# A change to a kernel

A Trainium2 kernel in raw Bass. Each change is traced through the code before it is run; then its result is given, and at the end why.

## The inputs

From the reference program:

~~~python
kernel_name = 'mk_hybrid_d1_jaxref_r8_379b2b'
~~~

The reference program's inputs, by name, type and shape:

~~~text
L0_attn_a_x: float32 [4, 512, 128]
L0_attn_a_Wq: float32 [128, 128]
L0_attn_a_Wk: float32 [128, 128]
L0_attn_a_Wv: float32 [128, 128]
L0_attn_a_Wo: float32 [128, 128]
L0_attn_a_bo: float32 [128]
L0_attn_b_A: float32 [256, 16]
L0_attn_b_Bm: float32 [256, 16]
L0_attn_b_Cm: float32 [16, 256]
L0_attn_b_Dv: float32 [256]
L0_attn_b_W_dt: float32 [256, 1]
L0_attn_b_conv_w: float32 [256, 1, 3]
L0_attn_b_W_in: float32 [512, 128]
L0_attn_b_W_out: float32 [128, 256]
L0_ffn_Wg: float32 [8, 128]
L0_ffn_bg: float32 [8]
L0_ffn_bias: float32 [8]
L0_ffn_W1: float32 [8, 512, 128]
L0_ffn_b1: float32 [8, 512]
L0_ffn_W2: float32 [8, 128, 512]
L0_ffn_b2: float32 [8, 128]
L0_ffn_Ws1: float32 [512, 128]
L0_ffn_bs1: float32 [512]
L0_ffn_Ws2: float32 [128, 512]
L0_ffn_bs2: float32 [128]
~~~

## The kernel

This version passes the check below. Parts that the changes do not touch are left out, as marked.

~~~python
from contextlib import ExitStack
import numpy as np
import concourse.bass as bass
from concourse import mybir
ALU = mybir.AluOpType
ACT = mybir.ActivationFunctionType
AX = mybir.AxisListType
F32 = mybir.dt.float32
F16 = mybir.dt.float16
I32 = mybir.dt.int32
BF16 = mybir.dt.bfloat16
P = 128
D = 128
B = 4
L = 512
TT = L // P
H = 16
HD = D // H
W2 = 64
MAX_AT = 6 * HD
E = 8
X = E + 1
F = 512
C = F // P
N = 16
ED = 256
K = 3
STEP_AT = 32
EPS = 1e-5
NEG_ROOT = 100.0
FFNS = 2
HP = H // 2
PAIRS = B * HP
QUADS = PAIRS // 2
MAX_UNITS = ((0, 1), (2,), (3,))
PROB_UNITS = ((0,), (1,), (2, 3))
PROB_AT = (0, L, 2 * L - P)
PROBS = sum(L - P * j for j in range(TT))
OW = 32
VW = 16
Q = 4
PIECES = 8
PIECE = X * F // PIECES
PRODUCTS = [(0, 0), (1, 0), (0, 1)]
ORDER = [E] + list(range(E))
GATE_PAD = 16
FFN_LINKS = 7
SCAN_LINKS = 9
X_SCALE = 2.0 ** 12
TOP = 2.0 ** 14
EXPONENT = 0x7F800000
TINY = 2.0 ** -60
RING = 3
def ring_order():
    order = [("xn", 0), ("qk", 0), ("v", 0), ("kT", 0, 0), ("qT", 0, 0), ("kT", 0, 1), ("qT", 0, 1)]
    order += [("S", 0, u) for u in range(3)]
    for n in range(PAIRS):
        a, p = divmod(n, HP)
        after = n + 1 < PAIRS
        if after:
            order += [("S", n + 1, 0), ("S", n + 1, 1)]
        order += [("T", n, 0)]
        if after:
            order += [("S", n + 1, 2)]
        order += [("T", n, 1)]
        if n >= 2 and n % 2 == 0:
            order += [("w", n // 2 - 1)]
        order += [("T", n, 2)]
        if a >= 1 and p == 1:
            order += [("at", a - 1)]
        if a >= 1 and p == 2:
            order += [("wo", a - 1)]
        if a + 1 < B:
            order += {0: [("xn", a + 1)], 1: [("qk", a + 1), ("v", a + 1)],
                      5: [("kT", a + 1, 0), ("qT", a + 1, 0)], 6: [("kT", a + 1, 1), ("qT", a + 1, 1)]}.get(p, [])
    return order + [("w", QUADS - 1), ("at", B - 1), ("wo", B - 1)]
TURN = {unit: i for i, unit in enumerate(ring_order())}
NT = 2 * B * L // P + E - 1
ROWS = 17 * 1024
TILES_OF = B * L // P
XG, GT, HT, YT = 4, 3, 3, 4
LAG = 3
S_AT = TILES_OF
ROW_AT = S_AT + NT
BASE_AT = ROW_AT + NT
ONES_AT = BASE_AT + E
MOD_AT = ONES_AT + E
PART_AT = MOD_AT + 1
GRIDS = PART_AT + 3
BANKS = 8
def bank_order():
    order = [("wa",), ("sw",)]
    def of_shared(r, b):
        return [("su", r, b, c) for c in range(C)]
    def of_tiles(r):
        for k in range(NT + LAG):
            if k < NT:
                yield ("tr", r, k)
            if 1 <= k <= NT:
                yield ("up", r, k - 1)
            if k >= LAG:
                yield ("dn", r, k - LAG)
    for i in range(B + 1):
        if i < B:
            order += [("gx", 0, i)]
        if i >= 1:
            order += [("gr", 0, i - 1)] + of_shared(0, i - 1)
        if i < B:
            order += [("gg", 0, i)]
        if i >= 1:
            order += [("rt", 0, i - 1), ("sd", 0, i - 1), ("ba", 0, i - 1)]
    order += of_tiles(0)
    for i in range(B + 2):
        if 1 <= i <= B:
            order += [("y", i - 1, 0), ("y", i - 1, 1)]
        if i < B:
            order += [("sx", i)]
        if i >= 2:
            order += [("gr", 1, i - 2)]
        if i < B:
            order += [("dt", i), ("xs", i, 0), ("xs", i, 1), ("xc", i, 0), ("xc", i, 1)]
        if i >= 2:
            order += of_shared(1, i - 2)
        if 1 <= i <= B:
            order += [("mo", i - 1)]
        if i >= 2:
            order += [("rt", 1, i - 2), ("sd", 1, i - 2), ("ba", 1, i - 2)]
        if 1 <= i <= B:
            order += [("gx", 1, i - 1), ("gg", 1, i - 1)]
    return order + list(of_tiles(1))
AT = {unit: i for i, unit in enumerate(bank_order())}
def bank_of(unit):
    return AT[unit] % BANKS
def count_of(unit):
    return AT[unit] // BANKS + 1
def uses(r, s, of, n):
    return r * len(range(s % of, n, of)) + s // of + 1
def hybrid_block_kernel(nc, x_in, wqkv_in, wo_in, bo_in, w1_in, b1_in, w2_in, b2_in, wg_in, gate_rows_in,
                        a_in, bm_in, cm_in, dv_in, wdt_in, conv_in, win_in, win_rows_in, wout_in, b1e_in, grids_in,
                        counts_in,
                        cos_in, sin_in, ident_dram, neg_eye_in, mask_qk_in, mask_kq_in, out):
    with ExitStack() as ctx:
        def sb(name, shape, dt=F32):
            return ctx.enter_context(nc.sbuf_tensor(name, shape, dt))
        def sem(name):
            return ctx.enter_context(nc.semaphore(name))
        ps = ctx.enter_context(nc.psum_tensor("ps", [P, 8, 512], F32))
# ... lines 148 to 247 left out
        def part(t, at, shape, dt=F32):
            size = int(np.prod(shape)) * (1 if dt == F32 else 2) // (1 if dt == F32 else 4)
            names = " ".join("abcd"[:len(shape)])
            sizes = dict(zip("abcd", shape))
            flat = t[:, at:at + size]
            return (flat if dt == F32 else flat.bitcast(dt)).rearrange(f"p ({names}) -> p {names}", **sizes)
        xf = part(heads_arena, 0, [2, TT, D])
        xnT2 = part(heads_arena, 1024, [2, L])
# ... lines 256 to 287 left out
        rows_dram = nc.dram_tensor("rows_dram", [ROWS, 2 * D], F16, kind="Internal")
        y_dram = nc.dram_tensor("y_dram", [ROWS, D], F32, kind="Internal")
# ... lines 290 to 312 left out
        split_done = sem("split_done")
        q2T_made = sem("q2T_made")
        q2T_ready = sem("q2T_ready")
        pv_cleared = sem("pv_cleared")
        pv_made = sem("pv_made")
# ... lines 318 to 361 left out
        def whole(t):
            return t[:] if not isinstance(t, bass.AP) else t
        def whole_row(t):
            return t.rearrange("p e f -> p (e f)" if len(t.shape) == 3 else "p e c d -> p (e c d)")
        def piece_of(t, piece):
            return whole_row(t)[:, piece * PIECE:(piece + 1) * PIECE]
        PV_BANK = 6
        Q2_BANK = 7
        def slot_of(unit):
            return TURN[unit] % RING
        def bank(unit, k=0):
            return 2 * slot_of(unit) + k
        def filled(unit):
            return TURN[unit] // RING + 1
        def half_bank(n):
            return ps[:, Q2_BANK, (n % 2) * (L // 2):(n % 2 + 1) * (L // 2)].bitcast(BF16)
        @block.sync
        def _(sp):
# ... lines 380 to 397 left out
            def tiles(r):
                def load(s):
                    sp.wait_ge(bank_full[bank_of(("tr", r, s - XG))], count_of(("tr", r, s - XG))) if s >= XG else None
                    row = sp.value_load(tile_row[0:1, s:s + 1], min_val=0, max_val=ROWS - P)
                    sp.dma_start(xg[:, s % XG, :], rows_dram.ap()[bass.ds(row, P), :]).then_inc(xg_loaded[s % XG], 16)
                def store(s):
                    sp.wait_ge(bank_free[bank_of(("dn", r, s))], count_of(("dn", r, s)))
                    row = sp.value_load(tile_row[0:1, s:s + 1], min_val=0, max_val=ROWS - P)
                    sp.dma_start(y_dram.ap()[bass.ds(row, P), :], y_t[:, s % YT, :]).then_inc(y_stored[s % YT], 16)
# ... lines 407 to 423 left out
            def inverse_root(n):
                pool.wait_ge(var_ready, n + 1)
                nc.gpsimd.tensor_tensor(rstd[:], var_eps[:], minus_half[:], ALU.pow).then_inc(rstd_ready, 1)
# ... lines 427 to 443 left out
            def add_bias(a):
                pool.wait_ge(xna_ready, (a + 1) * TT)
                nc.gpsimd.tensor_tensor(x_all[:, a], x_all[:, a], bo[:].unsqueeze(1).broadcast_to([P, TT, D]),
                                        ALU.add).then_inc(bias_added, 1)
            steps = [0]
            def link(ins):
                steps[0] += 1
                ins.then_inc(pool_step, 1)
                pool.wait_ge(pool_step, steps[0])
            def by_head(t):
                return t.rearrange("p t (k h d) -> p t k h d", k=2, h=H)
# ... lines 455 to 462 left out
                    def all_heads(table, part):
                        x = table[:, t, :, part]
                        return x.unsqueeze(2).broadcast_to([P, 2, H, x.shape[2]])
# ... lines 466 to 472 left out
                def q_slot(n):
                    return qt[:, :, :, n * HD:(n + 1) * HD]
                def k_slot(n):
                    return k_tok[:, :, :, n * HD:(n + 1) * HD]
# ... lines 477 to 503 left out
            def next_root():
                inverse_root(norms[0])
                norms[0] += 1
# ... lines 507 to 532 left out
            def scatter(r, b):
                g = r * B + b
                pool.wait_ge(idx_ready, g + 1)
                pool.wait_ge(rows_ready, g + 1)
                for t in range(TT):
                    for k in range(2):
                        nc.gpsimd.indirect_dma_start(rows_dram.ap(), bass.IndirectOffsetOnAxis(ap=idx[:, r, b, t, k:k + 1], axis=0),
                                                     xrow[:, b % 2, t].rearrange("p k d -> p (k d)"), None).then_inc(scattered[b], 16)
            def gather(r, b):
                if b == 0:
                    for q in range(YT):
                        pool.wait_ge(y_stored[q], 16 * (r + 1) * len(range(q, NT, YT)))
                if (r, b) >= (0, 2):
                    pool.wait_ge(combined, r * B + b - 1)
                for k in range(2):
                    for t in range(TT):
                        nc.gpsimd.indirect_dma_start(yg[:, b % 2, k, t, :], None, y_dram.ap(),
                                                     bass.IndirectOffsetOnAxis(ap=idx[:, r, b, t, k:k + 1], axis=0)
                                                     ).then_inc(gathered[b % 2], 16)
            for i in range(B + 1):
                if i < B:
                    next_root()
                if i == 0:
                    bias_table()
                if i < B:
                    split_rows(0, i)
                if i >= 1:
                    scatter(0, i - 1)
            for i in range(B + 2):
                if i < B:
                    gather(0, i)
                    next_root()
                    pool.wait_ge(xsf_ready, TT * (i + 1))
                    nc.gpsimd.tensor_tensor(x_all[:, i], x_all[:, i], xsf[:, i % 2], ALU.add).then_inc(residual_ready, 1)
                if i >= 2:
                    scatter(1, i - 2)
                if 1 <= i <= B:
                    next_root()
                    split_rows(1, i - 1)
            for b in range(B):
                gather(1, b)
        @block.scalar
        def _(act):
            def take(unit):
                act.wait_ge(slot_full[slot_of(unit)], filled(unit))
                return bank(unit)
            def queries_with_max(n):
                act.wait_ge(q2T_made, n + 1)
                nc.scalar.copy(q2T[:, n % 2, :], half_bank(n)).then_inc(q2T_ready, 1)
            def exps(n, u):
                of = take(("T", n, u))
                if u == 0 and n >= 2:
                    act.wait_ge(pv_made, n - 1)
                size = sum(L - P * j for j in PROB_UNITS[u])
                nc.scalar.activation(probs[:, n % 2, :, PROB_AT[u]:PROB_AT[u] + size], ps[:, of:of + 2, 0:size],
                                     ACT.Exp).then_inc(slot_free[slot_of(("T", n, u))], 1)
            def take_weighed(g):
                act.wait_ge(pv_made, 2 * g + 2)
                nc.scalar.copy(weighed[:], ps[:, PV_BANK, :]).then_inc(weighed_ready, 1)
            def pre_tokens(a):
                of = take(("xn", a))
                nc.scalar.copy(xnT[:], ps[:, of, :]).then_inc(slot_free[slot_of(("xn", a))], 1)
            def pre_queries_keys(a):
                of = take(("qk", a))
                nc.scalar.copy(qk_sb[:].rearrange("p t d -> p (t d)"),
                               ps[:, of:of + 2, :].rearrange("p a l -> p (a l)")).then_inc(slot_free[slot_of(("qk", a))], 1)
            def pre_values(a):
                of = take(("v", a))
                nc.scalar.copy(v_tok[:, a % 2, :, :, 0:HD],
                               ps[:, of, :].rearrange("p (t h d) -> p t h d", t=TT, h=H)).then_inc(slot_free[slot_of(("v", a))], 1)
            def pre_keys(a, half):
                of = take(("kT", a, half))
                nc.scalar.copy(kT[:, a % 2, 4 * half:4 * half + 4, :].rearrange("p a l -> p (a l)"),
                               ps[:, of:of + 2, :].rearrange("p a l -> p (a l)").bitcast(BF16)
                               ).then_inc(slot_free[slot_of(("kT", a, half))], 1)
            def post_tokens(a):
                of = take(("at", a))
                nc.scalar.copy(attT[:], ps[:, of, :]).then_inc(slot_free[slot_of(("at", a))], 1)
            def take_high_weights(k, piece):
                raw, parts, scale = ((w1_raw, w1, up_scale), (w2_raw, w2, down_scale))[k]
                if k == 0 and piece == 0:
                    act.wait_ge(scales_ready, 1)
                raw, high = piece_of(raw, piece), piece_of(parts[:, 0], piece)
                nc.scalar.activation(high, raw, ACT.Identity, scale=scale[:]).then_inc(high_ready, 1)
            pre_tokens(0)
            act.wait_ge(pads_set, 5)
            pre_values(0)
            pre_keys(0, 0)
            pre_keys(0, 1)
            for n in range(PAIRS):
                a, p = divmod(n, HP)
                queries_with_max(n)
                exps(n, 0)
                if n >= 2 and n % 2 == 0:
                    take_weighed(n // 2 - 1)
                exps(n, 1)
                exps(n, 2)
                if a >= 1 and p == 1:
                    post_tokens(a - 1)
                if a + 1 < B:
                    if p == 0:
                        pre_tokens(a + 1)
                    if p == 1:
                        pre_queries_keys(a + 1)
                        pre_values(a + 1)
                    if p in (5, 6):
                        pre_keys(a + 1, p - 5)
                if 11 <= n < 27:
                    take_high_weights((n - 11) // PIECES, (n - 11) % PIECES)
            take_weighed(QUADS - 1)
            post_tokens(B - 1)
            def take2(unit):
                act.wait_ge(bank_full[bank_of(unit)], count_of(unit))
                return bank_of(unit)
            of = take2(("wa",))
            nc.scalar.copy(wa[:], ps[0:N, of, 0:1]).then_inc(bank_free[of], 1)
            of = take2(("sw",))
            nc.scalar.copy(step_w[:], ps[:, of, 0:STEP_AT + N]).then_inc(bank_free[of], 1)
            def tokens_T(r, b):
                g = r * B + b
                of = take2(("gx", r, b))
                if g >= 2:
                    act.wait_ge(x16_ready, g - 1)
                nc.scalar.copy(xnT2[:, b % 2, :], ps[:, of, :]).then_inc(bank_free[of], 1)
            def gates(r, b):
                g = r * B + b
                of = take2(("gg", r, b))
                act.wait_ge(pads_set, 6)
                if g >= 2:
                    act.wait_ge(route_ready, g - 1)
                nc.scalar.activation(score[:, b % 2, :, 0:E], ps[:, of, 0:TT * E].rearrange("p (t e) -> p t e", t=TT),
                                     ACT.Sigmoid).then_inc(bank_free[of], 1)
            def shared_hidden(r, b):
                g = r * B + b
                for c in range(C):
                    of = take2(("su", r, b, c))
                    if c == 0 and g >= 1:
                        act.wait_ge(own_low_ready, 2 * g)
                    nc.scalar.activation(hid[:, c, :], ps[:, of, :], ACT.Gelu, bias=b1[:, E * C + c:E * C + c + 1],
                                         scale=up_back[:]).then_inc(bank_free[of], 1)
                    if c % 2 == 1:
                        act.wait_ge(bank_free[of], count_of(("su", r, b, c)))
                        act.wait_ge(bank_free[bank_of(("su", r, b, c - 1))], count_of(("su", r, b, c - 1)))
                        if g >= 1:
                            before = ("sd", (g - 1) // B, (g - 1) % B)
                            act.wait_ge(bank_full[bank_of(before)], count_of(before))
                        two = slice(c - 1, c + 1)
                        nc.scalar.activation(hid16[:, 0, two], hid[:, two], ACT.Identity,
                                             scale=hid_scale[:]).then_inc(own_high_ready, 1)
            def route_T(r, b):
                g = r * B + b
                of = take2(("rt", r, b))
                if g >= 1:
                    before = ("ba", (g - 1) // B, (g - 1) % B)
                    act.wait_ge(bank_full[bank_of(before)], count_of(before))
                nc.scalar.copy(routeT[:], ps[0:X, of, :]).then_inc(bank_free[of], 1)
            def tiles(r):
                for s in range(NT):
                    n = r * NT + s
                    of = take2(("up", r, s))
                    if n >= HT:
                        act.wait_ge(low_t_ready, n - HT + 1)
                    nc.scalar.activation(hid_t[:, n % HT, :], ps[:, of, :], ACT.Gelu, scale=up_back[:]).then_inc(bank_free[of], 1)
                    act.wait_ge(bank_free[of], count_of(("up", r, s)))
                    if n >= HT:
                        before = ("dn", (n - HT) // NT, (n - HT) % NT)
                        act.wait_ge(bank_full[bank_of(before)], count_of(before))
                    nc.scalar.activation(hid16_t[:, n % HT, 0, :], hid_t[:, n % HT, :], ACT.Identity,
                                         scale=hid_scale[:]).then_inc(high_t_ready, 1)
            def scan_first(b):
                of = take2(("sx", b))
                if b >= 2:
                    act.wait_ge(bank_full[bank_of(("xc", b - 2, 1))], count_of(("xc", b - 2, 1)))
                nc.scalar.copy(xsT[:, b % 2, :], ps[:, of, :]).then_inc(bank_free[of], 1)
# ... lines 707 to 722 left out
            def scan_gates(b):
                for c in range(2):
                    act.wait_ge(bank_free[bank_of(("y", b, c))], count_of(("y", b, c)))
                    if b >= 1:
                        act.wait_ge(z_ready, 2 * (b - 1) + c + 1)
                    nc.scalar.activation(gate[:, c, :], y[:, c, :], ACT.Sigmoid).then_inc(gate_ready, 1)
# ... lines 729 to 740 left out
                    scan_first(i)
                if 1 <= i <= B:
                    scan_gates(i - 1)
                if i < B:
                    scan_projected(i)
                if i >= 2:
                    shared_hidden(1, i - 2)
                    route_T(1, i - 2)
                if 1 <= i <= B:
                    tokens_T(1, i - 1)
                    gates(1, i - 1)
            tiles(1)
        @block.tensor
        def _(pe):
            def give(unit):
                if filled(unit) > 1:
                    pe.wait_ge(slot_free[slot_of(unit)], filled(unit) - 1)
                return bank(unit)
            def read_by(unit):
                pe.wait_ge(slot_free[slot_of(unit)], filled(unit))
            def pre_tokens(a):
                to = give(("xn", a))
                for t in range(TT):
                    pe.wait_ge(xna_ready, a * TT + t + 1)
                    mm = pe.transpose(ps[:, to, t * P:(t + 1) * P], xn[:, t, :], ident[:])
                mm.then_inc(slot_full[slot_of(("xn", a))], 1)
            def pre_queries_keys(a):
                to = give(("qk", a))
                read_by(("xn", a))
                for t in range(TT):
                    o = (t % 2) * 2 * D
                    mm = pe.matmul(ps[:, to + t // 2, o:o + 2 * D], xnT[:, t * P:(t + 1) * P], wqkv[:, 0:2 * D],
                                   start=True, stop=True)
                mm.then_inc(slot_full[slot_of(("qk", a))], 1)
            def pre_values(a):
                to = give(("v", a))
                for t in range(TT):
                    mm = pe.matmul(ps[:, to, t * D:(t + 1) * D], xnT[:, t * P:(t + 1) * P],
                                   wqkv[:, 2 * D:3 * D], start=True, stop=True)
                mm.then_inc(slot_full[slot_of(("v", a))], 1)
            def pair_T(to, tok, p):
                for t in range(TT):
                    mm = pe.transpose(to[:, t * P:(t + 1) * P],
                                      tok[:, t, 2 * p:2 * p + 2, :].rearrange("p h w -> p (h w)"), ident16[:])
                return mm
            def pre_T(a, name, half):
                to = give((name, a, half))
                if name == "kT" and half == 0:
                    pe.wait_ge(roped, a + 1)
                four = ps[:, to:to + 2, :].rearrange("p a l -> p (a l)").bitcast(BF16).rearrange("p (a l) -> p a l", a=4)
                for k in range(4):
                    mm = pair_T(four[:, k, :], k_tok[:] if name == "kT" else q_tok[:, a % 2], 4 * half + k)
                mm.then_inc(slot_full[slot_of((name, a, half))], 1)
            def scores(n, u):
                a, p = divmod(n, HP)
                to = give(("S", n, u))
                if u == 0 and p % 4 == 0:
                    read_by(("kT", a, p // 4))
                    read_by(("qT", a, p // 4))
                o = 0
                for t in MAX_UNITS[u]:
                    keys = P * (t + 1)
                    for h in range(2):
                        rows = slice(W2 * h, W2 * h + MAX_AT)
                        pe.matmul(ps[:, to + h, o:o + keys], q1T[rows, a % 2, p, t * P:(t + 1) * P],
                                  kT[rows, a % 2, p, 0:keys], start=True, stop=False)
                    for r in range(2):
                        for h in range(2):
                            rows = slice(W2 * h, W2 * h + W2)
                            mm = pe.matmul(ps[:, to + h, o + keys - P:o + keys], neg_eye[rows, r, :], mask_qk[rows, r, :],
                                           start=False, stop=(r == 1))
                    o += keys
                mm.then_inc(slot_full[slot_of(("S", n, u))], 1)
            def queries_with_max(n):
                a, p = divmod(n, HP)
                pe.wait_ge(split_done, n + 1)
                pair_T(half_bank(n), q_tok[:, a % 2], p).then_inc(q2T_made, 1)
            def scores_T(n, u):
                a, p = divmod(n, HP)
                to = give(("T", n, u))
                if u == 0:
                    pe.wait_ge(q2T_ready, n + 1)
                o = 0
                for j in PROB_UNITS[u]:
                    size = L - P * j
                    for h in range(2):
                        rows = slice(W2 * h, W2 * h + MAX_AT + 2)
                        pe.matmul(ps[:, to + h, o:o + size], kT[rows, a % 2, p, j * P:(j + 1) * P],
                                  q2T[rows, n % 2, j * P:L], start=True, stop=False)
                    for r in range(2):
                        for h in range(2):
                            rows = slice(W2 * h, W2 * h + W2)
                            mm = pe.matmul(ps[:, to + h, o:o + P], neg_eye[rows, r, :], mask_kq[rows, r, :],
                                           start=False, stop=(r == 1))
                    o += size
                mm.then_inc(slot_full[slot_of(("T", n, u))], 1)
            def weigh_values(n):
                a, p = divmod(n, HP)
                if p == 0:
                    read_by(("v", a))
                if n == 0:
                    pe.wait_ge(pv_cleared, 1)
                if n >= 2 and n % 2 == 0:
                    pe.wait_ge(weighed_ready, n // 2)
                read_by(("T", n, 2))
                for u in range(3):
                    at = PROB_AT[u]
                    for j in PROB_UNITS[u]:
                        size = L - P * j
                        for h in range(2):
                            quadrant = OW * (2 * (p % 2) + h)
                            mm = pe.matmul(ps[quadrant:quadrant + VW, PV_BANK, j * P:L], v_tok[:, a % 2, j, 2 * p + h, :],
                                           probs[:, n % 2, h, at:at + size], start=(j == 0), stop=(j == TT - 1))
                        at += size
                mm.then_inc(pv_made, 1)
            def weighed_T(g):
                to = give(("w", g))
                pe.wait_ge(weighed_ready, g + 1)
                for t in range(TT):
                    mm = pe.transpose(ps[:, to, t * P:(t + 1) * P], weighed[:, t * P:(t + 1) * P], ident[:])
                mm.then_inc(slot_full[slot_of(("w", g))], 1)
            def post_tokens(a):
                to = give(("at", a))
                read_by(("w", 4 * a + 3))
                for t in range(TT):
                    mm = pe.transpose(ps[:, to, t * P:(t + 1) * P], att[:, t, :], ident[:])
                mm.then_inc(slot_full[slot_of(("at", a))], 1)
            def project(a):
                to = give(("wo", a))
                read_by(("at", a))
                for t in range(TT):
                    mm = pe.matmul(ps[:, to, t * D:(t + 1) * D], attT[:, t * P:(t + 1) * P], wo[:], start=True, stop=True)
                mm.then_inc(slot_full[slot_of(("wo", a))], 1)
            pe.wait_ge(ident_in, 16)
            pre_tokens(0)
            pe.wait_ge(consts_in, 16 * len(attn_loads))
            pre_queries_keys(0)
            pre_values(0)
            pe.wait_ge(ident16_ready, 1)
            pe.wait_ge(pads_set, 6)
            for half in range(2):
                pre_T(0, "kT", half)
                pre_T(0, "qT", half)
            for u in range(3):
                scores(0, u)
            for n in range(PAIRS):
                a, p = divmod(n, HP)
                after = n + 1 < PAIRS
                if after:
                    scores(n + 1, 0)
                    scores(n + 1, 1)
                queries_with_max(n)
                if n >= 1:
                    weigh_values(n - 1)
                scores_T(n, 0)
                if after:
                    scores(n + 1, 2)
                scores_T(n, 1)
                if n >= 2 and n % 2 == 0:
                    weighed_T(n // 2 - 1)
                scores_T(n, 2)
                if a >= 1 and p == 1:
                    post_tokens(a - 1)
                if a >= 1 and p == 2:
                    project(a - 1)
                if a + 1 < B:
                    if p == 0:
                        pre_tokens(a + 1)
                    if p == 1:
                        pre_queries_keys(a + 1)
                        pre_values(a + 1)
                    if p in (5, 6):
                        pre_T(a + 1, "kT", p - 5)
                        pre_T(a + 1, "qT", p - 5)
            weigh_values(PAIRS - 1)
            weighed_T(QUADS - 1)
            post_tokens(B - 1)
            project(B - 1)
            read_by(("wo", B - 1))
            pe.wait_ge(scan_in, 16 * len(scan_loads))
            pe.wait_ge(ffn_in, 16 * len(ffn_loads))
            pe.wait_ge(low_ready, 2 * PIECES)
            given = [0]
            def give2(unit):
                assert AT[unit] == given[0], unit
                given[0] += 1
                if AT[unit] >= BANKS:
                    pe.wait_ge(bank_free[bank_of(unit)], count_of(unit) - 1)
                return bank_of(unit)
            def read2(unit):
                pe.wait_ge(bank_free[bank_of(unit)], count_of(unit))
            def full(unit, mm):
                mm.then_inc(bank_full[bank_of(unit)], 1)
            to = give2(("wa",))
            for c in range(2):
                mm = pe.matmul(ps[0:N, to, 0:1], a_mat[:, c, :], wdt[:, c:c + 1], start=(c == 0), stop=(c == 1))
            full(("wa",), mm)
            to = give2(("sw",))
            pe.wait_ge(wb_ready, 1)
            for c in range(2):
                mm = pe.matmul(ps[:, to, 0:STEP_AT + N], win_rows[:, c, :], step_inner[:, c, :], start=(c == 0), stop=(c == 1))
            full(("sw",), mm)
            def tokens_T(r, b):
                g = r * B + b
                to = give2(("gx", r, b))
                for t in range(TT):
                    pe.wait_ge(xf_ready, g * TT + t + 1)
                    mm = pe.transpose(ps[:, to, t * P:(t + 1) * P], xf[:, b % 2, t, :], ident[:])
                full(("gx", r, b), mm)
            def gates(r, b):
                to = give2(("gg", r, b))
                read2(("gx", r, b))
                pe.matmul(ps[:, to, 0:TT * E], ones[:], gate_rows[:].rearrange("r t e -> r (t e)"), start=True,
                          stop=False, skip_group_check=True)
                for t in range(TT):
                    mm = pe.matmul(ps[:, to, t * E:(t + 1) * E], xnT2[:, b % 2, t * P:(t + 1) * P], wg[:], start=False,
                                   stop=True, skip_group_check=True)
                full(("gg", r, b), mm)
            def ranks(r, b):
                to = give2(("gr", r, b))
                pe.wait_ge(sel_ready, r * B + b + 1)
                flat = sel[:].rearrange("p t e -> p (t e)")
                pe.matmul(ps[:, to, 0:TT * E], counts[:, 0, :], flat, start=True, stop=False, skip_group_check=True)
                for k in range(TT):
                    mm = pe.matmul(ps[:, to, (k + 1) * E:(TT + 1) * E], counts[:, 1, :], flat[:, 0:(TT - k) * E],
                                   start=False, stop=(k == TT - 1), skip_group_check=True)
                full(("gr", r, b), mm)
            def shared_up(r, b):
                pe.wait_ge(x16_ready, r * B + b + 1)
                for c in range(C):
                    to = give2(("su", r, b, c))
                    for k, (w, v) in enumerate(PRODUCTS):
                        mm = pe.matmul(ps[:, to, :], w1[:, w, E, c * P:(c + 1) * P], x16T[:, b % 2, v, :],
                                       start=(k == 0), stop=(k == 2))
                    full(("su", r, b, c), mm)
            def route_T(r, b):
                to = give2(("rt", r, b))
                pe.wait_ge(route_ready, r * B + b + 1)
                for t in range(TT):
                    mm = pe.transpose(ps[0:X, to, t * P:(t + 1) * P], route[:, t, :], ident[:])
                full(("rt", r, b), mm)
# ... lines 982 to 993 left out
            def bias_outputs(r, b):
                to = give2(("ba", r, b))
                read2(("rt", r, b))
                for t in range(TT):
                    mm = pe.matmul(ps[:, to, t * D:(t + 1) * D], routeT[:, t * P:(t + 1) * P], b2[:], start=True, stop=True)
                full(("ba", r, b), mm)
# ... lines 1000 to 1003 left out
                def turn(s):
                    to = give2(("tr", r, s))
                    pe.wait_ge(xg_loaded[s % XG], 16 * uses(r, s, XG, NT))
                    half = ps[:, to, 0:P].bitcast(F16)
                    for v in range(2):
                        mm = pe.transpose(half[:, v * P:(v + 1) * P], xg[:, s % XG, v * D:(v + 1) * D], ident_f16[:])
                    full(("tr", r, s), mm)
# ... lines 1011 to 1040 left out
            def scan_first(b):
                to = give2(("sx", b))
                for t in range(TT):
                    pe.wait_ge(xsf_ready, b * TT + t + 1)
                    mm = pe.transpose(ps[:, to, t * P:(t + 1) * P], xsf[:, b % 2, t, :], ident[:])
                full(("sx", b), mm)
# ... lines 1047 to 1059 left out
            def scan_outputs(b):
                pe.wait_ge(state_ready, b + 1)
                for c in range(2):
                    to = give2(("y", b, c))
                    mm = pe.matmul(ps[:, to, :], cm[:, c * P:(c + 1) * P], state[:, b % 2, :], start=True, stop=True)
                    full(("y", b, c), mm)
# ... lines 1066 to 1108 left out
        def _(dve):
            class Links:
                def __init__(self, semaphore):
                    self.semaphore, self.n = semaphore, 0
                def __call__(self, ins):
                    self.n += 1
                    ins.then_inc(self.semaphore, 1)
                    dve.wait_ge(self.semaphore, self.n)
# ... lines 1117 to 1119 left out
            def take(unit):
                dve.wait_ge(slot_full[slot_of(unit)], filled(unit))
                return bank(unit)
            def norm_stats(src, link):
                for t in range(TT):
                    ins = nc.vector.bn_stats(stats[:, t, :], src[:, t, :])
                link(ins)
                mean_e, sq_e, mean_o, sq_o = (stats[:, :, i] for i in (1, 2, 4, 5))
                nc.vector.tensor_tensor(mean_sum[:], mean_e, mean_o, ALU.add)
                nc.vector.tensor_tensor(mean_dif[:], mean_e, mean_o, ALU.subtract)
                link(nc.vector.scalar_tensor_tensor(sq_sum[:], sq_e, D * EPS, sq_o, ALU.add, ALU.add))
                nc.vector.tensor_scalar(mean[:], mean_sum[:], 0.5, None, ALU.mult)
                link(nc.vector.scalar_tensor_tensor(mean_dif[:], mean_dif[:], 0.25, mean_dif[:], ALU.mult, ALU.mult))
                nc.vector.scalar_tensor_tensor(var_eps[:], sq_sum[:], 1.0 / D, mean_dif[:], ALU.mult,
                                               ALU.add).then_inc(var_ready, 1)
            def norm_apply(n, src, to, ready):
                dve.wait_ge(rstd_ready, n + 1)
                for t in range(TT):
                    nc.vector.tensor_scalar(to[:, t, :], src[:, t, :], mean[:, t:t + 1], rstd[:, t:t + 1],
                                            ALU.subtract, ALU.mult).then_inc(ready, 1)
# ... lines 1140 to 1146 left out
                    def all_heads(table, part):
                        x = table[:, t, :, part]
                        return x.unsqueeze(2).broadcast_to([P, 2, H, x.shape[2]])
# ... lines 1150 to 1157 left out
                def q_slot(n):
                    return q_tok[:, 0, :, :, n * HD:(n + 1) * HD]
                def k_slot(n):
                    return k_tok[:, :, :, n * HD:(n + 1) * HD]
# ... lines 1162 to 1175 left out
            def pre_queries(a, half):
                of = take(("qT", a, half))
                nc.vector.tensor_copy(q1T[:, a % 2, 4 * half:4 * half + 4, :].rearrange("p a l -> p (a l)"),
                                      ps[:, of:of + 2, :].rearrange("p a l -> p (a l)").bitcast(BF16)
                                      ).then_inc(slot_free[slot_of(("qT", a, half))], 1)
            def row_max(n, u):
                p = n % HP
                of, o = take(("S", n, u)), 0
                for t in MAX_UNITS[u]:
                    keys = P * (t + 1)
                    ins = nc.vector.tensor_reduce(row_maxima[:, t, 2 * p:2 * p + 2], ps[:, of:of + 2, o:o + keys],
                                                  AX.X, ALU.max)
                    o += keys
                ins.then_inc(slot_free[slot_of(("S", n, u))], 1)
            def split_max(n):
                a, p = divmod(n, HP)
                heads = slice(2 * p, 2 * p + 2)
                for u in range(3):
                    dve.wait_ge(slot_free[slot_of(("S", n, u))], filled(("S", n, u)))
                core_link(nc.vector.tensor_copy(q_tok[:, a % 2, :, heads, MAX_AT], row_maxima[:, :, heads]))
                core_link(nc.vector.tensor_tensor(max_rest[:], row_maxima[:, :, heads],
                                                  q_tok[:, a % 2, :, heads, MAX_AT], ALU.subtract))
                nc.vector.tensor_copy(q_tok[:, a % 2, :, heads, MAX_AT + 1], max_rest[:]).then_inc(split_done, 1)
            def divide(g):
                a, q = divmod(g, 4)
                of = take(("w", g))
                if q == 0 and a >= 1:
                    dve.wait_ge(slot_full[slot_of(("at", a - 1))], filled(("at", a - 1)))
                sums = ps[:, of, :].rearrange("p (t h w) -> p t h w", t=TT, h=Q)
                core_link(nc.vector.reciprocal(rec[:], sums[:, :, :, HD]))
                nc.vector.tensor_tensor(att[:, :, Q * q * HD:Q * (q + 1) * HD].rearrange("p t (h d) -> p t h d", h=Q),
                                        sums[:, :, :, 0:HD], rec[:].unsqueeze(3).broadcast_to([P, TT, Q, HD]),
                                        ALU.mult).then_inc(slot_free[slot_of(("w", g))], 1)
            def attention_post(a):
                of = take(("wo", a))
                dve.wait_ge(bias_added, a + 1)
                nc.vector.tensor_tensor(x_all[:, a].rearrange("p t d -> p (t d)"), ps[:, of, :],
                                        x_all[:, a].rearrange("p t d -> p (t d)"),
                                        ALU.add).then_inc(slot_free[slot_of(("wo", a))], 1)
            steps = [0]
            def prep(ins):
                steps[0] += 1
                ins.then_inc(prep_step, 1)
                dve.wait_ge(prep_step, steps[0])
            def find_tops(k, piece):
                n = k * PIECES + piece
                if n == 0:
                    dve.wait_ge(ffn_in, 16 * len(ffn_loads))
                nc.vector.tensor_reduce(tops_part[:, n:n + 1], piece_of((w1_raw, w2_raw)[k], piece), AX.X, ALU.max,
                                        apply_absolute_value=True).then_inc(tops_part_ready, 1)
            def join_tops():
                dve.wait_ge(tops_part_ready, 2 * PIECES)
                nc.vector.tensor_reduce(tops[:, 0:2], tops_part[:].rearrange("p (k n) -> p k n", k=2), AX.X, ALU.max)
                nc.vector.tensor_reduce(tops[:, 2:3], b1[:], AX.X, ALU.max,
                                        apply_absolute_value=True).then_inc(tops_found, 1)
            def take_low_weights(k, piece):
                raw, parts, scale = ((w1_raw, w1, up_scale), (w2_raw, w2, down_scale))[k]
                raw, high, low = (piece_of(t, piece) for t in (raw, parts[:, 0], parts[:, 1]))
                dve.wait_ge(high_ready, k * PIECES + piece + 1)
                nc.vector.scalar_tensor_tensor(low, raw, scale[:], high, ALU.mult,
                                               ALU.subtract).then_inc(low_ready, 1)
            def set_scales():
                dve.wait_ge(bounds_ready, 1)
                prep(nc.vector.scalar_tensor_tensor(bounds[:, 3:4], bounds[:, 0:1], float(D), bounds[:, 2:3],
                                                    ALU.mult, ALU.add))
                prep(nc.vector.tensor_scalar(bounds[:], bounds[:], TINY, None, ALU.max))
                prep(nc.vector.tensor_scalar(powers[:].bitcast(I32), bounds[:].bitcast(I32), EXPONENT, None,
                                             ALU.bitwise_and))
                prep(nc.vector.reciprocal(inverses[:], powers[:]))
                nc.vector.tensor_scalar(up_scale[:], inverses[:, 0:1], TOP, None, ALU.mult)
                nc.vector.tensor_scalar(down_scale[:], inverses[:, 1:2], TOP, None, ALU.mult)
                nc.vector.tensor_scalar(hid_scale[:], inverses[:, 3:4], TOP, None, ALU.mult)
                nc.vector.tensor_scalar(up_back[:], powers[:, 0:1], 1.0 / (TOP * X_SCALE), None, ALU.mult)
                prep(nc.vector.tensor_scalar(back_root[:], powers[:, 1:2], 1.0 / (TOP * TOP), None, ALU.mult))
                nc.vector.tensor_tensor(down_back[:], back_root[:], powers[:, 3:4], ALU.mult).then_inc(scales_ready, 1)
            def scan_weights():
                dve.wait_ge(scan_in, 16 * len(scan_loads))
                dve.wait_ge(pads_set, 6)
                for c in range(2):
                    ins = nc.vector.tensor_scalar(step_inner[:, c, 0:N], bm[:, c, :], wdt[:, c:c + 1], None, ALU.mult)
                ins.then_inc(wb_ready, 1)
            nc.vector.memset(ps[:, PV_BANK, :], 0.0).then_inc(pv_cleared, 1)
            dve.wait_ge(x_loaded[0], 16)
            norm_stats(x_all[:, 0], pre_link)
            dve.wait_ge(ident_in, 16)
            nc.vector.tensor_copy(ident_f16[:], ident[:])
            nc.vector.tensor_copy(ident16[:], ident[:]).then_inc(ident16_ready, 1)
            norm_apply(0, x_all[:, 0], xn, xna_ready)
            dve.wait_ge(consts_in, 16 * len(attn_loads))
            dve.wait_ge(pads_set, 3)
            rope_first()
            dve.wait_ge(x_loaded[1], 16)
            norm_stats(x_all[:, 1], pre_link)
            pre_queries(0, 0)
            pre_queries(0, 1)
            for u in range(3):
                row_max(0, u)
            split_max(0)
            for n in range(PAIRS):
                a, p = divmod(n, HP)
                if p == 0 and a + 1 < B:
                    norm_apply(a + 1, x_all[:, a + 1], xn, xna_ready)
                if n + 1 < PAIRS:
                    for u in range(3):
                        row_max(n + 1, u)
                    split_max(n + 1)
                if n >= 2 and n % 2 == 0:
                    divide(n // 2 - 1)
                if a >= 1 and p == 2:
                    attention_post(a - 1)
                if a + 1 < B and p in (5, 6):
                    pre_queries(a + 1, p - 5)
                if p == HP - 1 and a + 2 < B:
                    dve.wait_ge(x_loaded[a + 2], 16)
                    norm_stats(x_all[:, a + 2], pre_link)
                if n < 8:
                    find_tops(2 * n // PIECES, 2 * n % PIECES)
                    find_tops((2 * n + 1) // PIECES, (2 * n + 1) % PIECES)
                if n == 7:
                    join_tops()
                if n == 10:
                    set_scales()
                if 12 <= n < 28:
                    take_low_weights((n - 12) // PIECES, (n - 12) % PIECES)
                if n == 28:
                    scan_weights()
            divide(QUADS - 1)
            attention_post(B - 1)
            def take2(unit):
                dve.wait_ge(bank_full[bank_of(unit)], count_of(unit))
                return bank_of(unit)
            norms = [B]
            def next_apply(src, to, ready):
                norm_apply(norms[0], src, to, ready)
                norms[0] += 1
            def tokens(r, b):
                g = r * B + b
                if g >= 2:
                    before = ("gx", (g - 2) // B, (g - 2) % B)
                    dve.wait_ge(bank_full[bank_of(before)], count_of(before))
                    dve.wait_ge(rows_ready, g - 1)
                next_apply(x_all[:, b], xf[:, b % 2], xf_ready)
            def tokens_split(r, b):
                g = r * B + b
                dve.wait_ge(bank_free[bank_of(("gx", r, b))], count_of(("gx", r, b)))
                if g >= 2:
                    before = ("su", (g - 2) // B, (g - 2) % B, C - 1)
                    dve.wait_ge(bank_full[bank_of(before)], count_of(before))
                post_link(nc.vector.tensor_scalar(x16T[:, b % 2, 0, :], xnT2[:, b % 2, :], X_SCALE, None, ALU.mult))
                nc.vector.scalar_tensor_tensor(x16T[:, b % 2, 1, :], xnT2[:, b % 2, :], X_SCALE, x16T[:, b % 2, 0, :],
                                               ALU.mult, ALU.subtract).then_inc(x16_ready, 1)
            def choose(r, b):
                g = r * B + b
                sc = score[:, b % 2]
                dve.wait_ge(bank_free[bank_of(("gg", r, b))], count_of(("gg", r, b)))
                for t in range(TT):
                    ins = nc.vector.max(best[:, t, :], sc[:, t, :])
                post_link(ins)
                post_link(nc.vector.tensor_copy(taken[:, :, 0:2], best[:, :, 0:2]))
                nc.vector.memset(spacer[:], 0.0)
                for t in range(TT):
                    ins = nc.vector.match_replace(left[:, t, :], taken[:, t, :], sc[:, t, :], -2.0)
                post_link(ins)
                if g >= 1:
                    for name in ("gr", "rt"):
                        before = (name, (g - 1) // B, (g - 1) % B)
                        dve.wait_ge(bank_full[bank_of(before)], count_of(before))
                nc.vector.tensor_scalar(sel[:], left[:, :, 0:E], -1.5, None, ALU.is_lt).then_inc(sel_ready, 1)
                dve.wait_ge(sel_ready, g + 1)
                nc.vector.tensor_tensor(route[:, :, 0:E], sc[:, :, 0:E], sel[:], ALU.mult).then_inc(route_ready, 1)
                dve.wait_ge(route_ready, g + 1)
            def place(r, b):
                g = r * B + b
                if b == 0:
                    post_link(nc.vector.tensor_copy(filled_rows[:], grids[:, BASE_AT:BASE_AT + E]))
                of = take2(("gr", r, b))
                earlier = ps[:, of, 0:(TT + 1) * E].rearrange("p (t e) -> p t e", e=E)
                post_link(nc.vector.tensor_tensor(rows_of[:], earlier[:, 0:TT], filled_rows[:].unsqueeze(1).broadcast_to([P, TT, E]),
                                                  ALU.add))
                nc.vector.tensor_tensor(filled_rows[:], earlier[:, TT], filled_rows[:], ALU.add).then_inc(bank_free[of], 1)
                post_link(nc.vector.tensor_tensor(rows_of[:], rows_of[:], sel[:], ALU.mult))
                nc.vector.tensor_reduce(two_rows[:, :, 1], rows_of[:], AX.X, ALU.max)
# ... lines 1358 to 1384 left out
            def shared_low(r, b):
                g = r * B + b
                for half in range(2):
                    two = slice(2 * half, 2 * half + 2)
                    dve.wait_ge(own_high_ready, g * 2 + half + 1)
                    nc.vector.scalar_tensor_tensor(hid16[:, 1, two], hid[:, two], hid_scale[:], hid16[:, 0, two], ALU.mult,
                                                   ALU.subtract).then_inc(own_low_ready, 1)
# ... lines 1392 to 1409 left out
                def low(s):
                    n = r * NT + s
                    dve.wait_ge(high_t_ready, n + 1)
                    nc.vector.scalar_tensor_tensor(hid16_t[:, n % HT, 1, :], hid_t[:, n % HT, :], hid_scale[:],
                                                   hid16_t[:, n % HT, 0, :], ALU.mult, ALU.subtract).then_inc(low_t_ready, 1)
                def results(s):
                    of = take2(("dn", r, s))
                    if r * NT + s >= YT:
                        if s >= YT or r == 1:
                            dve.wait_ge(y_stored[s % YT], 16 * (uses(r, s, YT, NT) - 1))
                    nc.vector.tensor_copy(y_t[:, s % YT, :], ps[:, of, 0:D]).then_inc(bank_free[of], 1)
# ... lines 1421 to 1438 left out
            def scan_apply(b):
                if b >= 2:
                    dve.wait_ge(residual_ready, b - 1)
                    dve.wait_ge(bank_full[bank_of(("sx", b - 2))], count_of(("sx", b - 2)))
                next_apply(x_all[:, b], xsf[:, b % 2], xsf_ready)
# ... lines 1444 to 1479 left out
            def scan_z(b):
                for c in range(2):
                    dve.wait_ge(gate_ready, b * 2 + c + 1)
                    post_link(nc.vector.tensor_tensor(diff[:, c, :], diff[:, c, :], gate[:, c, :], ALU.mult))
                    if b >= 1:
                        dve.wait_ge(bank_full[bank_of(("mo", b - 1))], count_of(("mo", b - 1)))
                    nc.vector.tensor_tensor(z[:, c, :], diff[:, c, :], y[:, c, :], ALU.add).then_inc(z_ready, 1)
            def scan_add(b):
                of = take2(("mo", b))
                dve.wait_ge(residual_ready, b + 1)
                x_flat = x_all[:, b].rearrange("p t d -> p (t d)")
                nc.vector.tensor_tensor(x_flat, ps[:, of, :], x_flat, ALU.add).then_inc(bank_free[of], 1)
                dve.wait_ge(bank_free[of], count_of(("mo", b)))
# ... lines 1493 to 1540 left out
def shape_constants():
# ... lines 1542 to 1546 left out
    def table(a):
        a = np.broadcast_to(a.reshape(TT, P, 1, HD), (TT, P, 2, HD)) * scale
        return a.transpose(1, 0, 2, 3).astype(np.float32)
    def halves(a):
        return np.tile(a.reshape(2, W2, P).transpose(1, 0, 2), (2, 1, 1)).astype(mybir.dt.np(BF16))
# ... lines 1552 to 1567 left out
def kernel(**inputs):
# ... lines 1569 to 1575 left out
    arrays = {
# ... lines 1577 to 1595 left out
        "b1e": np.tile(a["L0_ffn_b1"], (3, 1)),
# ... lines 1597 to 1600 left out
    for name, v in arrays.items():
        v = np.ascontiguousarray(v)
        given[f"in_{name}"] = v
        args.append(nc.dram_tensor(f"in_{name}", v.shape, mybir.dt.from_np(v.dtype), kind="ExternalInput").ap())
    out = nc.dram_tensor("out_x", (B, L, D), F32, kind="ExternalOutput").ap()
# ... lines 1606 to 1609 left out
~~~

## The check

Each version is built for the chip and then run in the instruction-level simulator with its race detector on. The run must end, and the outputs must be finite and agree with the reference within bounds. A version can fail by a data race, a semaphore race, a deadlock, NaN or inf, wrong values, a read of memory that it has not written, or a refusal by the build. The simulator fills memory that was never written with NaN and refuses most reads of bytes that still belong to an earlier tile.

## Change 1, to the kernel above

~~~diff
--- before.py
+++ after.py
@@ -53,19 +53,18 @@
 RING = 3
 def ring_order():
     order = [("xn", 0), ("qk", 0), ("v", 0), ("kT", 0, 0), ("qT", 0, 0), ("kT", 0, 1), ("qT", 0, 1)]
-    order += [("S", 0, u) for u in range(3)]
+    order += [("S", n, u) for n in range(2) for u in range(3)]
     for n in range(PAIRS):
         a, p = divmod(n, HP)
-        after = n + 1 < PAIRS
-        if after:
-            order += [("S", n + 1, 0), ("S", n + 1, 1)]
+        ahead = n + 2 < PAIRS
+        order += [("S", n + 2, 0)] if ahead else []
         order += [("T", n, 0)]
-        if after:
-            order += [("S", n + 1, 2)]
+        order += [("S", n + 2, 1)] if ahead else []
         order += [("T", n, 1)]
+        order += [("S", n + 2, 2)] if ahead else []
+        order += [("T", n, 2)]
         if n >= 2 and n % 2 == 0:
             order += [("w", n // 2 - 1)]
-        order += [("T", n, 2)]
         if a >= 1 and p == 1:
             order += [("at", a - 1)]
         if a >= 1 and p == 2:
@@ -619,9 +618,11 @@
             pre_values(0)
             pre_keys(0, 0)
             pre_keys(0, 1)
+            queries_with_max(0)
             for n in range(PAIRS):
                 a, p = divmod(n, HP)
-                queries_with_max(n)
+                if n + 1 < PAIRS:
+                    queries_with_max(n + 1)
                 exps(n, 0)
                 if n >= 2 and n % 2 == 0:
                     take_weighed(n // 2 - 1)
@@ -814,6 +815,8 @@
             def queries_with_max(n):
                 a, p = divmod(n, HP)
                 pe.wait_ge(split_done, n + 1)
+                if n >= 1:
+                    pe.wait_ge(q2T_ready, n)
                 pair_T(half_bank(n), q_tok[:, a % 2], p).then_inc(q2T_made, 1)
             def scores_T(n, u):
                 a, p = divmod(n, HP)
@@ -881,24 +884,28 @@
             for half in range(2):
                 pre_T(0, "kT", half)
                 pre_T(0, "qT", half)
-            for u in range(3):
-                scores(0, u)
+            for n in range(2):
+                for u in range(3):
+                    scores(n, u)
+            queries_with_max(0)
             for n in range(PAIRS):
                 a, p = divmod(n, HP)
-                after = n + 1 < PAIRS
-                if after:
-                    scores(n + 1, 0)
-                    scores(n + 1, 1)
-                queries_with_max(n)
+                ahead = n + 2 < PAIRS
+                if ahead:
+                    scores(n + 2, 0)
+                if n + 1 < PAIRS:
+                    queries_with_max(n + 1)
+                scores_T(n, 0)
+                if ahead:
+                    scores(n + 2, 1)
                 if n >= 1:
                     weigh_values(n - 1)
-                scores_T(n, 0)
-                if after:
-                    scores(n + 1, 2)
                 scores_T(n, 1)
+                if ahead:
+                    scores(n + 2, 2)
+                scores_T(n, 2)
                 if n >= 2 and n % 2 == 0:
                     weighed_T(n // 2 - 1)
-                scores_T(n, 2)
                 if a >= 1 and p == 1:
                     post_tokens(a - 1)
                 if a >= 1 and p == 2:
@@ -1268,17 +1275,18 @@
             norm_stats(x_all[:, 1], pre_link)
             pre_queries(0, 0)
             pre_queries(0, 1)
-            for u in range(3):
-                row_max(0, u)
-            split_max(0)
+            for n in range(2):
+                for u in range(3):
+                    row_max(n, u)
+                split_max(n)
             for n in range(PAIRS):
                 a, p = divmod(n, HP)
                 if p == 0 and a + 1 < B:
                     norm_apply(a + 1, x_all[:, a + 1], xn, xna_ready)
-                if n + 1 < PAIRS:
+                if n + 2 < PAIRS:
                     for u in range(3):
-                        row_max(n + 1, u)
-                    split_max(n + 1)
+                        row_max(n + 2, u)
+                    split_max(n + 2)
                 if n >= 2 and n % 2 == 0:
                     divide(n // 2 - 1)
                 if a >= 1 and p == 2:
~~~

### Trace

1. The diff, hunk by hunk.
- `ring_order`: the prologue gains ("S",1,u); trip n holds S(n+2,0), T(n,0), S(n+2,1), T(n,1), S(n+2,2), T(n,2), then ("w"). This touches TURN, so slots, banks 0–5, `slot_full` and `slot_free`.
- ACT: `queries_with_max(0)` moves before the loop and n+1 runs in trip n (`q2T_made`, `q2T_ready`, `q2T[:, n%2]`, bank 7).
- PE `queries_with_max`: new wait `q2T_ready >= n`.
- PE loop: scores two pairs ahead, `weigh_values(n-1)` after `scores_T(n,0)`, `weighed_T` after `scores_T(n,2)` (`pv_made`, `weighed_ready`, `probs`, bank 6).
- DVE: `row_max` and `split_max` two pairs ahead (`row_maxima`, `q_tok`, `split_done`).

2. Does PE fill slots in ring order? Its loop gives S, T, S, T, S, T, w, at, wo, xn, qk, v, kT, qT, as the list does. Prologue turns: xn0=0, qk0=1, v0=2, kT00=3, qT00=4, kT01=5, qT01=6, S0=7–9, S1=10–12. Trip 0: S(2,0)=13, T(0,0)=14, S(2,1)=15, T(0,1)=16, S(2,2)=17, T(0,2)=18, xn1=19. Each `give` needs the reader of turn−3, so the counts line up.

3. Prologue and trip 0: is there a cycle? S1 needs the slots of S0, freed by `row_max(0,u)`. PE `queries_with_max(0)` needs `split_done >= 1`. S(2,0) needs `row_max(1,0)`. `queries_with_max(1)` needs `split_done >= 2` and `q2T_ready >= 1`, both raised in the prologues. ACT copies q2T(1), then runs `exps(0,0)`. S(2,1) needs `row_max(1,2)`, T(0,1) needs `row_max(2,0)`, S(2,2) needs `exps(0,0)`, T(0,2) needs `row_max(2,1)`. DVE first runs `norm_apply(1)`, which waits on `rstd_ready >= 2` from GpSimd, whose lines are left out. Every printed wait is met.

4. Even trip, n=2. ACT order: `queries_with_max(3)`, `exps(2,0)`, `take_weighed(0)`, `exps(2,1)`, `exps(2,2)`.
- `exps(2,0)` waits `pv_made >= n-1 = 1`, raised by `weigh_values(0)` in PE trip 1.
- `take_weighed(0)` waits `pv_made >= 2`, raised by `weigh_values(1)` in PE trip 2, after S(4,1).
- Trip 1 holds S(3,0)=20, T(1,0)=21, S(3,1)=22, T(1,1)=23, S(3,2)=24, T(1,2)=25, qk1=26, v1=27. Trip 2: S(4,0)=28 needs T(1,2) read; T(2,0)=29 needs qk1; S(4,1)=30 needs v1. ACT reads all three in its trip 1.
- `weigh_values(1)` has `read_by(("T",1,2))`: turn 25, slot 1, `filled` = 9, and `slot_free[1]` reaches 9 at `exps(1,2)`. Before PE reaches this wait it has filled S(4,0), turn 28, also slot 1, and DVE `row_max(4,0)` can raise the value to 10. PE already waited in `give(("S",4,0))` for `slot_free[1] >= filled-1 = 9` before filling turn 28, so increment 9 precedes increment 10 and the later wait is implied. No second increment can stand in for the ninth.
- `weighed_T(0)` at the end of trip 2 waits `weighed_ready >= 1`; w0=34 needs T(2,1)=31 read by `exps(2,1)`. No cycle.
- `weigh_values(2)` in trip 3 waits `weighed_ready >= 1`, so bank 6 is rewritten only after ACT's copy. `weigh_values(1)` comes before `pv_made` = 2.

5. Bank 7. PE's transpose for pair n+1 waits `q2T_ready >= n+1`, the completion of ACT's copy of pair n. ACT's copy of n+1 waits `q2T_made >= n+2`. The two engines alternate strictly, which is what the Trainium skill, "PSUM — Partial Sum Buffer", demands of two engines on one bank and quadrant, whatever the columns.

6. `q2T[:, (n+1)%2]` is overwritten in ACT trip n, and its last reader is `scores_T(n-1,2)`. ACT ran `exps(n-1,2)` in trip n−1 after `slot_full` of T(n−1,2), which is raised on that unit's last matmul. Closed by that `take`. `probs[:, n%2]` is protected by `pv_made >= n-1`.

7. `weighed`: `take_weighed(g)` overwrites it at n=2g+2, and `weighed_T(g-1)` read it at the end of PE trip 2g. `pv_made >= 2g+2` comes from a matmul issued later. The same page states that matmuls start and complete in program order, so the read has finished.

8. Crossing a batch, a=0. Trip 5 ends with kT(1,0), qT(1,0); trip 6 ends with kT(1,1), qT(1,1). `scores(8,0)` now runs at the start of trip 6 with `read_by(("kT",1,0))` and `read_by(("qT",1,0))`. ACT `pre_keys(1,0)` and DVE `pre_queries(1,0)` run in their trip 5, after `split_max(7)`. Met. `scores(12,0)` runs in trip 10, after half 1.

9. Can `split_max` now collide with `pre_T` on `q_tok`? `split_max(8)` runs in DVE trip 6 and writes `q_tok[:, 1, :, 0:2, MAX_AT]`. `pre_T(1,"qT",1)` at the end of PE trip 6 reads `tok[:, t, 2p:2p+2, :]` for p=4..7, heads 8–15, which are disjoint from heads 0–1. Half 0 was read in trip 5, and DVE took its `slot_full` in `pre_queries(1,0)` before `split_max(8)`. `split_max(9)` in trip 7 follows `pre_queries(1,1)`. In the prologue `split_max(1)` follows both `pre_queries(0,·)`. Closed.

10. The rope for a+1 writes `q_tok[:, (a+1)%2]` and `k_tok` from `qk_sb` after p=1 and is awaited by `roped >= a+1`; its lines are left out. From the printed lines, the last reader of that `q_tok` half is PE `queries_with_max(8a-1)`, which now runs a trip earlier, and the last `split_max` on that half also runs earlier. `kT[:, (a+1)%2]` is written at p=5, long after `scores_T(8a-1,·)`.

11. `xn`, `att`, `attT`.
- `norm_apply(a+1)` at DVE trip 8a overwrites `xn`, read by `pre_tokens(a)` in PE trip 8a−8. For a=0, DVE has taken qT(0,·), filled after it. Later ones have taken S units filled later.
- w(4a+3) is filled at trip 8a+8, p=0; `post_tokens` at p=1 has `read_by(("w",4a+3))`, and `divide(4a+3)` runs in DVE trip 8a+8 after `split_max(8a+10)`, whose S units come before w in the ring.
- `divide(4)` at n=10 waits for ("at",0), filled in trip 9.
- `attention_post(0)` follows `divide(4)` in DVE trip 10; wo0 follows w4 in the ring. wo needs the reader three turns back, T(10,2)'s neighbour S(12,2), which is read earlier in that trip.

12. Order of the readers. ACT takes T0, T1, T2, at, xn, qk, v, kT; DVE takes S0, S1, S2, w, wo, qT. Both follow ring order. At p=5, kT(1,0) needs T(5,1) read, qT needs S(7,2), and S(8,0) needs T(5,2): all reachable. `split_max`'s waits on `slot_free` of S(n,u) could be overtaken by ACT freeing turn+3, but PE fills that turn only after the awaited value.

13. Last trips. At n=30 and 31 there are no S units: T(30,0..2), w14, T(31,0..2), w15, at3, wo3. `split_max(31)` runs in DVE trip 29 and PE `queries_with_max(31)` in trip 30. `split_done` and `q2T_made` both total 32. `weigh_values(30)` runs in trip 31 and needs `weighed_ready >= 15` from ACT trip 30, which needs `pv_made >= 30` from `weigh_values(29)` in trip 30. The tail is unchanged. No buffer grows and no operand changes.

14. No cycle, unordered access or miscount appears in the printed lines. The riskiest new access is PE's earlier transpose into bank 7 while ACT reads the other half, closed by `pe.wait_ge(q2T_ready, n)`; next is `split_max(8)` beside `pre_T(1,"qT",1)`, closed by disjoint heads. The GpSimd attention lines remain unseen. The forecast is a pass.

Verdict before the run: it passes the check (chance of passing: 80 in 100).

### Result

The version passed the check. It also gave the right result on a Trainium2 chip.

## Why change 1 passed

A near version failed with a data race:

~~~text
PsumBankConflict: PSUM bank conflict (core 0): PE WRITE(ps) and the earlier Activation READ(ps) both use PSUM bank 7, partitions 0-31, and nothing orders them: the earlier instruction is Activation instruction #5 and engine PE is only synchronized with Activation instructions through #4.
Prior Instruction I-3107 : ACT TensorCopy wait:S[q2T_made]>=1 out=[dt.bfloat16@q2T_set:[[1024, 128], [1, 512]]] in=[dt.bfloat16@ps_set+7168:[[8192, 128], [1, 512]]]  update:S[q2T_ready]++1
[cut]
~~~

From that version to this one:

~~~diff
--- before.py
+++ after.py
@@ -816,4 +816,6 @@
                 a, p = divmod(n, HP)
                 pe.wait_ge(split_done, n + 1)
+                if n >= 1:
+                    pe.wait_ge(q2T_ready, n)
                 pair_T(half_bank(n), q_tok[:, a % 2], p).then_inc(q2T_made, 1)
             def scores_T(n, u):
~~~

The weakest place was PSUM bank 7. `half_bank(n)` gives even and odd pairs the two halves of one bank: TensorE transposes pair n+1 into one half, ScalarE copies pair n out of the other. The rule comes from the Trainium skill, "PSUM — Partial Sum Buffer": two engines on one bank and quadrant collide even at disjoint columns.

The original kernel needed no such wait in `queries_with_max`, because `scores_T(n, 0)` with `pe.wait_ge(q2T_ready, n + 1)` came before `queries_with_max(n + 1)`. The change puts `queries_with_max(n + 1)` ahead of `scores_T(n, 0)`, so that protection is gone. The added `pe.wait_ge(q2T_ready, n)` restores it: the transpose of pair n waits for the copy of pair n−1 to complete.

The near version lacks those two lines. Its message names I-3107, the copy waiting on `q2T_made>=1`, which is pair 0, ScalarE's fifth instruction after `pre_tokens`, `pre_values` and two `pre_keys`. TensorE knew ScalarE only through #4, from `give(("S",0,1))`: turn 8 reuses the slot of kT(0,1), turn 5. The unnamed write is likely the transpose of pair 1. Message and skill page agree. The chip run of this version was right; no chip run of the near version is shown.

The trace in hindsight. The forecast was right. Step 5 decided it: it tied `pe.wait_ge(q2T_ready, n)` to the bank rule, and the near version's conflict confirms that risk. Step 10 has one false count: it says that the rope for batch a+1 is awaited by `roped >= a+1`. `pre_T(a, name, half)` waits with `pe.wait_ge(roped, a + 1)`, so batch a+1 is awaited at `roped >= a+2`; the change does not touch this wait, and the verdict does not rest on it. The other steps hold on recount. Steps 3 and 10 rested on left-out GpSimd and rope lines; the passing run settles those for the checker, and the chip run gave the right result.

To carry over. When a pipeline is deepened so that a TensorE write into one half of a PSUM bank moves ahead of the call whose wait used to cover ScalarE's read of the other half, check that a wait ahead of the write still covers that read, such as its own wait on the reader's completion semaphore; disjoint columns do not separate two engines.
